# A change to a kernel

A Trainium2 kernel in Tile. Each change is traced through the code before it is run; then its result is given, and at the end why.

## The inputs

From the reference program:

~~~python
kernel_name = 'mk_flamingo_gated_d1_seqx_r2_ee6b0b'
~~~

The reference program's inputs, by name, type and shape:

~~~text
x: float32 [32, 100, 512]
ctx_1024: float32 [32, 722, 512]
mask_BxS2_bk1: bool [32, 722]
g_xattn: float32 [1]
g_ffn: float32 [1]
L0_xattn_W: float32 [512, 512]
L0_xattn_final_v: float32 [1, 512]
L0_ffn_clip_x: float32 [1]
L0_ffn_clip_down: float32 [1]
L0_ffn_w_gate: float32 [1408, 512]
L0_ffn_w_up: float32 [1408, 512]
L0_ffn_w_down: float32 [512, 1408]
~~~

## The kernel

This version passes the check below.

~~~python
import math
from contextlib import ExitStack
from functools import partial
import concourse.bass as bass
import concourse.tile as tile
from concourse import mybir
from concourse.masks import make_identity
from concourse._compat import with_exitstack
F32 = mybir.dt.float32
F32R = mybir.dt.float32r
BF16 = mybir.dt.bfloat16
I32 = mybir.dt.int32
U8 = mybir.dt.uint8
AF = mybir.ActivationFunctionType
ALU = mybir.AluOpType
AX = mybir.AxisListType
PSUM = bass.MemoryType.PSUM
P = 128
B, S, D = 32, 100, 512
S2 = 722
NL = 4
FF = 1408
NFC = D // P
NIC = FF // P
GB = 4
NG = B // GB
NP = B // 2
TB = GB * S
NT = B * S
NTT = NT // P
LN_EPS = 1e-5
QMAX = 127.0
MAGIC = 12582912.0
MASKED = -1e30
def _plan():
    order = [r for g in range(NG) for r in (g, B // 2 - 1 - g, B // 2 + g, B - 1 - g)]
    caps = []
    for r in order:
        u = (B - r) / (B + 1)
        c = S2 // 4 * (u + 0.75 * math.sqrt(u * (1.0 - u) / (B + 2))) + 1.0
        caps.append(min(S2 // 4, 2 * math.ceil(c / 2)))
    return order, caps
ORDER, CAPS = _plan()
NKG = [sum(CAPS[g * GB : (g + 1) * GB]) for g in range(NG)]
KMAX = max(CAPS)
NX = 16
def first_key(i):
    return sum(CAPS[i // GB * GB : i])
class Common:
    def __init__(self, nc, **kw):
        self.nc = nc
        self.__dict__.update(kw)
    def ln_stats(self, pool, src, mv, b):
        nc = self.nc
        st = pool.tile([S, nc.vector.BN_STATS_DIM], F32, tag="bnst", name=f"bnst{b}")
        nc.vector.bn_stats(st, src)
        nc.vector.bn_aggr(mv[:, b, :], st)
    def ln_rstd(self, mv, rstd, b0, n):
        nc, sl = self.nc, slice(b0, b0 + n)
        nc.gpsimd.tensor_scalar(rstd[:, sl], mv[:, sl, 1], LN_EPS, 1.0, ALU.add, ALU.mult)
        nc.gpsimd.tensor_tensor(rstd[:, sl], rstd[:, sl], self.nhalf[:, :n], ALU.pow)
    def ln_apply(self, dst, src, mv, rstd, b):
        self.nc.vector.tensor_scalar(dst, src, mv[:, b, 0:1], rstd[:, b : b + 1], ALU.subtract, ALU.mult)
    def weight_tile(self, pool, ps, src, row0, width, scale_col, dst):
        nc = self.nc
        pieces = [(c, min(D, width - c)) for c in range(0, width, D)]
        name = f"{dst.name}_{row0}"
        ws, wqs, inv = {}, {}, {}
        def load(k):
            c, n = pieces[k]
            ws[k] = pool.tile([P, n], F32, tag="wnat", bufs=4, name=f"wn_{name}_{c}")
            nc.sync.dma_start(out=ws[k], in_=src[row0 : row0 + P, c : c + n])
        def scale():
            big = pool.tile([P, len(pieces)], F32, tag="wbig", name=f"wb_{name}")
            for k in range(len(pieces)):
                nc.vector.tensor_reduce(big[:, k : k + 1], ws[k], AX.X, ALU.max, apply_absolute_value=True)
            if len(pieces) > 1:
                nc.vector.tensor_reduce(big[:, 0:1], big, AX.X, ALU.max)
            nc.vector.tensor_scalar_mul(scale_col, big[:, 0:1], 1.0 / QMAX)
            inv[0] = pool.tile([P, 1], F32, tag="winv", name=f"wi_{name}")
            nc.vector.reciprocal(inv[0], scale_col)
        def quantise(k):
            c, n = pieces[k]
            w = ws.pop(k)
            wqs[k] = pool.tile([P, n], BF16, tag="wq", bufs=4, name=f"wq_{name}_{c}")
            nc.gpsimd.tensor_scalar(w, w, inv[0], MAGIC, ALU.mult, ALU.add)
            nc.gpsimd.tensor_scalar(wqs[k], w, -MAGIC, 1.0, ALU.add, ALU.mult)
        def transpose(k):
            c0, m = pieces[k][0] // P, pieces[k][1] // P
            wq = wqs.pop(k)
            tp = ps.tile([P, m, P], BF16, tag="misc", name=f"wtp_{name}_{c0}")
            for c in range(m):
                nc.tensor.transpose(tp[:, c, :], wq[:, c * P : (c + 1) * P], self.identb)
            nc.scalar.copy(dst[:, c0 : c0 + m, row0 : row0 + P], tp)
        return load, scale, [(partial(quantise, k), partial(transpose, k)) for k in range(len(pieces))]
    def x2_prep(self, pool, ps, xn, i):
        nc = self.nc
        tp = ps.tile([P, NFC, S], F32, tag="misc", name=f"x2tp{i}")
        for c in range(NFC):
            nc.tensor.transpose(tp[:, c, :], xn[:, c * P : (c + 1) * P], self.ident[:S, :S])
        t = pool.tile([P, NFC * S], F32, tag="xs2", name=f"xs2_{i}")
        tp = tp.rearrange("p c s -> p (c s)")
        nc.scalar.copy(t, tp)
        nc.vector.tensor_reduce(self.amax[:, i : i + 1], tp, AX.X, ALU.max, apply_absolute_value=True)
        return lambda: nc.sync.dma_start(out=self.xn2_dram[bass.ds(self.batch(i), 1)].rearrange("o p n -> p (o n)"), in_=t)
    def weight_work(self):
        c = self
        work = [(c.w_gate, i * P, D, c.sg[:, i : i + 1], c.wgT) for i in range(NIC)]
        work += [(c.w_up, i * P, D, c.su[:, i : i + 1], c.wuT) for i in range(NIC)]
        work += [(c.w_down, i * P, FF, c.sd[:, i : i + 1], c.wdT) for i in range(NFC)]
        return work
def general_attention(tc, cm):
    nc = tc.nc
    KC = (S2 + P - 1) // P
    KLAST = S2 - (KC - 1) * P
    NFULL = (KC - 1) * P
    HALVES = ((0, 362), (362, 360))
    with ExitStack() as es:
        p2 = es.enter_context(tc.tile_pool(name="gp2", bufs=2))
        ps_k = es.enter_context(tc.tile_pool(name="gps_k", bufs=2, space=PSUM))
        ps_1 = es.enter_context(tc.tile_pool(name="gps_1", bufs=1, space=PSUM))
        wT = p2.tile([P, NFC, D], F32, name="wT", bufs=1)
        nc.sync.dma_start(out=wT, in_=cm.w_t.rearrange("(c p) h -> p c h", p=P))
        ctxT, vnat, msk, qT, kT, prob, pv, sums = ({} for _ in range(8))
        xr = cm.xr
        def load_x(g):
            for i in range(g * GB, (g + 1) * GB):
                cm.load_x(i)
        def load_ctx(b):
            v = cm.batch(b)
            c = p2.tile([P, S2 * NFC], F32, tag="ctxT", name=f"gctxT{b}")
            nc.sync.dma_start(out=c, in_=cm.ctx_t[bass.ds(v, 1)].rearrange("o p n -> p (o n)"))
            m = p2.tile([S, S2], U8, tag="mask", name=f"gmask{b}")
            nc.sync.dma_start(out=m, in_=cm.mask[bass.ds(v, 1), :].to_broadcast([S, S2]))
            t = p2.tile([P, KC, D], F32, tag="vnat", name=f"gvnat{b}")
            nc.sync.dma_start(out=t[:, : KC - 1, :],
                              in_=cm.ctx_nat[bass.ds(v, 1), :NFULL, :].rearrange("o (c p) d -> p (o c) d", p=P))
            nc.sync.dma_start(out=t[:KLAST, KC - 1, :],
                              in_=cm.ctx_nat[bass.ds(v, 1), NFULL:, :].rearrange("o p d -> p (o d)"))
            ctxT[b], msk[b], vnat[b] = c.rearrange("p (k c e) -> p k c e", c=NFC, e=2), m, t
        def ln1(g):
            for j in range(GB):
                cm.ln_stats(p2, xr[g * GB + j], cm.mv1, g * GB + j)
            cm.ln_rstd(cm.mv1, cm.rstd1, g * GB, GB)
        def ln2(g):
            cm.ln_rstd(cm.mv2, cm.rstd2, g * GB, GB)
            for j in range(GB):
                b = g * GB + j
                cm.ln_apply(xr[b], xr[b], cm.mv2, cm.rstd2, b)
                cm.x2_prep(p2, ps_1, xr[b], b)()
        def q_pair(pr):
            xnT = p2.tile([P, NFC, 2 * S], F32, tag="xnT", name=f"gxnT{pr}", bufs=1)
            for j in range(2):
                b = 2 * pr + j
                xn = p2.tile([S, D], F32, tag="xn", name=f"gxn{b}")
                cm.ln_apply(xn, xr[b], cm.mv1, cm.rstd1, b)
                tp = ps_1.tile([P, NFC, S], F32, tag="misc", name=f"gxtp{b}")
                for c in range(NFC):
                    nc.tensor.transpose(tp[:, c, :], xn[:, c * P : (c + 1) * P], cm.ident[:S, :S])
                nc.scalar.copy(xnT[:, :, j * S : (j + 1) * S], tp)
            q = p2.tile([P, NL, 2 * S], F32, tag="qT", name=f"gqT{pr}")
            for lp in range(NL // 2):
                qp = ps_1.tile([P, 2, 2 * S], F32, tag="misc", name=f"gqp{pr}_{lp}")
                for k in range(2):
                    l = 2 * lp + k
                    for c in range(NFC):
                        nc.tensor.matmul(qp[:, k, :], wT[:, c, l * P : (l + 1) * P], xnT[:, c, :],
                                         start=(c == 0), stop=(c == NFC - 1))
                for k in range(2):
                    l = 2 * lp + k
                    nc.vector.tensor_scalar(q[:, l, :], qp[:, k, :], 0.0, cm.fv[:, l : l + 1], ALU.max, ALU.mult)
            qT[pr] = q
        def k_proj(b, l):
            k = p2.tile([P, S2], F32, tag="kT", name=f"gkT{b}_{l}", bufs=3)
            for k0, n in HALVES:
                kp = ps_k.tile([P, n], F32, tag="kp", name=f"gkp{b}_{l}_{k0}")
                for c in range(NFC):
                    nc.tensor.matmul(kp, wT[:, c, l * P : (l + 1) * P],
                                     ctxT[b][:, k0 // 2 : (k0 + n) // 2, c, :],
                                     start=(c == 0), stop=(c == NFC - 1))
                if k0 == 0:
                    nc.scalar.activation(k[:, :n], kp, AF.Relu)
                else:
                    nc.vector.tensor_scalar_max(k[:, k0:], kp, 0.0)
            kT[b, l] = k
        def scores(b, l):
            k, pr = kT.pop((b, l)), b // 2
            sp = ps_1.tile([S, 2, 512], F32, tag="sc", name=f"gsc{b}_{l}")
            e = p2.tile([S, S2], F32, tag="prob", name=f"gprob{b}_{l}", bufs=3)
            for a, (k0, n) in enumerate(HALVES):
                nc.tensor.matmul(sp[:, a, :n], qT[pr][:, l, (b % 2) * S : (b % 2 + 1) * S], k[:, k0 : k0 + n],
                                 start=True, stop=True)
            for a, (k0, n) in enumerate(HALVES):
                nc.vector.scalar_tensor_tensor(e[:, k0 : k0 + n], msk[b][:, k0 : k0 + n], MASKED, sp[:, a, :n],
                                               ALU.mult, ALU.add)
            nmax = p2.tile([S, 1], F32, tag="nmax", name=f"gnmax{b}_{l}")
            nc.vector.tensor_reduce(nmax, e, AX.X, ALU.max, negate=True)
            if l == 0:
                sums[b] = p2.tile([S, NL], F32, tag="sums", name=f"gsums{b}")
            nc.scalar.activation(e, e, AF.Exp, bias=nmax, accum_out=sums[b][:, l : l + 1])
            prob[b, l] = e
        def prob_t(b, l):
            e = prob.pop((b, l))
            tp = ps_1.tile([P, 2, 512], F32, tag="pT", name=f"gpT{b}_{l}")
            eT = p2.tile([P, KC, S], F32, tag="eT", name=f"geT{b}_{l}")
            for c in range(KC - 1):
                nc.tensor.transpose(tp[:, 0, c * S : (c + 1) * S], e[:, c * P : (c + 1) * P], cm.ident[:S, :S])
            nc.tensor.transpose(tp[:KLAST, 1, :S], e[:, (KC - 1) * P :], cm.ident[:S, :S])
            nc.vector.tensor_copy(eT[:, : KC - 1, :].rearrange("p c s -> p (c s)"), tp[:, 0, : (KC - 1) * S])
            nc.scalar.copy(eT[:KLAST, KC - 1, :], tp[:KLAST, 1, :S])
            return eT
        def attend(b, l, eT):
            if l == 0:
                pv[b] = ps_1.tile([S, D], F32, tag="pv", name=f"gpv{b}")
            cols = slice(l * P, (l + 1) * P)
            for c in range(KC):
                kc = P if c < KC - 1 else KLAST
                nc.tensor.matmul(pv[b][:, cols], eT[:kc, c, :], vnat[b][:kc, c, cols],
                                 start=(c == 0), stop=(c == KC - 1))
            if l == NL - 1:
                r = p2.tile([S, NL], F32, tag="r", name=f"gr{b}")
                nc.vector.reciprocal(r, sums.pop(b))
                nc.vector.tensor_scalar_mul(r, r, cm.tanh_x[:S])
                for ll in range(NL):
                    cols = slice(ll * P, (ll + 1) * P)
                    nc.vector.scalar_tensor_tensor(xr[b][:, cols], pv[b][:, cols], r[:, ll : ll + 1], xr[b][:, cols],
                                                   ALU.mult, ALU.add)
                nc.sync.dma_start(out=cm.x2_dram[bass.ds(cm.batch(b), 1)].rearrange("o s d -> s (o d)"), in_=xr[b])
                cm.ln_stats(p2, xr[b], cm.mv2, b)
        weights = cm.weight_work()
        load_ctx(0)
        load_x(1)
        load_ctx(1)
        ln1(0)
        ln1(1)
        steps = [(b, l) for b in range(B) for l in range(NL)]
        n = len(steps)
        for i in range(n + 2):
            if i < n:
                b, l = steps[i]
                k_proj(b, l)
                if i == 0:
                    q_pair(0)
            eT = prob_t(*steps[i - 2]) if i >= 2 else None
            if 1 <= i <= n:
                scores(*steps[i - 1])
            if i >= 2:
                pb, pl = steps[i - 2]
                attend(pb, pl, eT)
                if pl == NL - 1:
                    if pb + 2 < B:
                        load_ctx(pb + 2)
                    if pb % GB == GB - 1:
                        g = pb // GB
                        ln2(g)
                        if g + 2 < NG:
                            load_x(g + 2)
                            ln1(g + 2)
            if i < n:
                if b % 2 == 1 and l == 1 and b // 2 + 1 < B // 2:
                    q_pair(b // 2 + 1)
                elif weights and b >= 2:
                    load, scale, parts = cm.weight_tile(p2, ps_1, *weights.pop(0))
                    for k in range(len(parts)):
                        load(k)
                    scale()
                    for part in parts:
                        for step in part:
                            step()
        assert not weights
def short_attention(tc, cm):
    nc = tc.nc
    with ExitStack() as es:
        p2 = es.enter_context(tc.tile_pool(name="w2", bufs=2))
        ps = es.enter_context(tc.tile_pool(name="wps", bufs=2, space=PSUM))
        nmask = p2.tile([B, KMAX], BF16, name="nmask", bufs=1)
        cH, cL, xn1, xT, qT, kT, val, prob, xn2, store, bias = ({} for _ in range(11))
        xr = cm.xr
        def load_ctx(g):
            for i in range(g * GB, (g + 1) * GB):
                cm.load_ctx(i)
        def load_v(i):
            v, val[i] = cm.batch(i), []
            for c in range(chunks(i)):
                t = p2.tile([P, D], F32, tag="v", name=f"v{i}_{c}", bufs=11)
                k0 = S2 - (chunks(i) - c) * P
                nc.sync.dma_start(out=t, in_=cm.ctx_nat[bass.ds(v, 1), k0 : k0 + P, :].rearrange("o p d -> p (o d)"))
                val[i].append(t)
        def chunks(i):
            return (CAPS[i] + P - 1) // P
        def split_ctx(g, each=False):
            cH[g] = p2.tile([P, NFC, NKG[g]], F32R, tag="cH", name=f"cH{g}", bufs=1)
            cL[g] = p2.tile([P, NFC, NKG[g]], F32R, tag="cL", name=f"cL{g}", bufs=1)
            pieces = [(first_key(i), CAPS[i]) for i in range(g * GB, (g + 1) * GB)] if each else [(0, NKG[g])]
            for k0, n in pieces:
                r = cm.raw[:, k0 * NFC : (k0 + n) * NFC].rearrange("p (k c e) -> p c k e", c=NFC, e=2)
                H, L = (t[g][:, :, k0 : k0 + n].rearrange("p c (k e) -> p c k e", e=2) for t in (cH, cL))
                nc.scalar.copy(H, r)
                nc.vector.tensor_tensor(L, r, H.bitcast(F32), ALU.subtract)
        def normalise(dst, src, mv, rstd, i):
            nb = p2.tile([S, 1], F32, tag="nb", name=f"nb_{dst.name}", bufs=3)
            nc.vector.scalar_tensor_tensor(nb, mv[:, i, 0:1], -1.0, rstd[:, i : i + 1], ALU.mult, ALU.mult)
            nc.scalar.activation(dst, src, AF.Identity, bias=nb, scale=rstd[:, i : i + 1])
        def ln1(i, n):
            for k in range(i, i + n):
                cm.ln_stats(p2, xr[k], cm.mv1, k)
            cm.ln_rstd(cm.mv1, cm.rstd1, i, n)
        def x_apply(i):
            xn1[i] = p2.tile([S, D], F32, tag="xn", name=f"xn{i}")
            normalise(xn1[i], xr[i], cm.mv1, cm.rstd1, i)
        def x_prep(i):
            g, j = i // GB, i % GB
            if j == 0:
                xT[g] = tuple(p2.tile([P, NFC, TB], F32R, tag=f"xT{n}", name=f"xT{n}{g}", bufs=1) for n in "HL")
            xn = xn1.pop(i)
            tp = ps.tile([P, NFC, S], F32, tag="misc", name=f"xtp{i}")
            for c in range(NFC):
                nc.tensor.transpose(tp[:, c, :], xn[:, c * P : (c + 1) * P], cm.ident[:S, :S])
            H, L = (t[:, :, j * S : (j + 1) * S] for t in xT[g])
            nc.scalar.copy(H, tp)
            nc.vector.tensor_tensor(L, tp, H.bitcast(F32), ALU.subtract)
        def project(dst, l, H, L):
            cols = slice(l * P, (l + 1) * P)
            terms = [(w, t, c) for w, t in ((cm.wH, H), (cm.wL, H), (cm.wH, L)) for c in range(NFC)]
            for n, (w, t, c) in enumerate(terms):
                nc.tensor.matmul(dst, w[:, c, cols], t[:, c, :], start=(n == 0), stop=(n == len(terms) - 1))
        def q_proj(g, l):
            if l == 0:
                qT[g] = p2.tile([P, NL, TB], F32, tag="qT", name=f"qT{g}")
            qp = ps.tile([P, TB], F32, tag="kp", name=f"qp{g}_{l}")
            project(qp, l, *xT[g])
            nc.vector.tensor_scalar(qT[g][:, l, :], qp, 0.0, cm.fv[:, l : l + 1], ALU.max, ALU.mult)
        def k_proj(g, l):
            if l == 0:
                kT[g] = p2.tile([P, NL, NKG[g]], F32, tag="kT", name=f"kT{g}")
            kp = ps.tile([P, NKG[g]], F32, tag="kp", name=f"kp{g}_{l}")
            project(kp, l, cH[g], cL[g])
            nc.scalar.activation(kT[g][:, l, :], kp, AF.Relu)
        units = [(i, h0, NL // chunks(i)) for i in range(B) for h0 in range(0, NL, NL // chunks(i))]
        of_group = [[n for n, u in enumerate(units) if u[0] // GB == g] for g in range(NG)]
        def scores(n):
            i, h0, nh = units[n]
            g, j, c = i // GB, i % GB, CAPS[i]
            w, k0 = chunks(i) * P, first_key(i)
            sp = ps.tile([S, nh, w], F32, tag="sc", name=f"sc{n}")
            nc.tensor.matmul(sp[:, :, :c], cm.pick[:, i : i + 1].to_broadcast([B, S]),
                             nmask[:, KMAX - c :].rearrange("b (o k) -> b o k", o=1).to_broadcast([B, nh, c]),
                             start=True, stop=False)
            for h in range(nh):
                nc.tensor.matmul(sp[:, h, :c], qT[g][:, h0 + h, j * S : (j + 1) * S], kT[g][:, h0 + h, k0 : k0 + c],
                                 start=False, stop=(h == nh - 1))
            e = p2.tile([S, nh, w], F32, tag="e", name=f"e{n}", bufs=3)
            if c < w:
                nc.gpsimd.memset(e[:, :, : w - c], 0.0)
            nmax = p2.tile([S, nh], F32, tag="nmax", name=f"nmax{n}")
            nc.vector.tensor_reduce(nmax, sp[:, :, :c], AX.X, ALU.max, negate=True)
            sums = p2.tile([S, nh], F32, tag="sums", name=f"sums{n}", bufs=3)
            for h in range(nh):
                nc.scalar.activation(e[:, h, w - c :], sp[:, h, :c], AF.Exp, bias=nmax[:, h : h + 1],
                                     accum_out=sums[:, h : h + 1])
            prob[n] = e, sums
        def prob_t(n):
            e, sums = prob[n]
            e = e.rearrange("s h k -> s (h k)")
            tp = ps.tile([P, 4, S], F32, tag="pT", name=f"pT{n}", bufs=1)
            for c in range(4):
                nc.tensor.transpose(tp[:, c, :], e[:, c * P : (c + 1) * P], cm.ident[:S, :S])
            eT = p2.tile([P, 4, S], F32, tag="eT", name=f"eT{n}")
            nc.scalar.copy(eT, tp)
            r = p2.tile([S, units[n][2], 1], F32, tag="r", name=f"r{n}")
            nc.vector.reciprocal(r[:, :, 0], sums)
            nc.vector.tensor_scalar_mul(r, r, cm.tanh_x[:S])
            prob[n] = eT, r
        def attend(n):
            i, h0, nh = units[n]
            eT, r = prob.pop(n)
            m = chunks(i)
            pv = ps.tile([S, nh, P], F32, tag="pv", name=f"pv{n}", bufs=1)
            for h in range(nh):
                cols = slice((h0 + h) * P, (h0 + h + 1) * P)
                for c in range(m):
                    nc.tensor.matmul(pv[:, h, :], eT[:, h * m + c, :], val[i][c][:, cols],
                                     start=(c == 0), stop=(c == m - 1))
            t = p2.tile([S, nh, P], F32, tag="av", name=f"av{n}")
            nc.vector.tensor_tensor(t, pv, r.to_broadcast([S, nh, P]), ALU.mult)
            xs = xr[i][:, h0 * P : (h0 + nh) * P]
            nc.gpsimd.tensor_tensor(xs, xs, t.rearrange("s h d -> s (h d)"), ALU.add)
        def ln2(i):
            cm.ln_stats(p2, xr[i], cm.mv2, i)
            cm.ln_rstd(cm.mv2, cm.rstd2, i, 1)
        def x2_apply(i):
            xn2[i] = p2.tile([S, D], F32, tag="xn2", name=f"xn2_{i}")
            normalise(xn2[i], xr[i], cm.mv2, cm.rstd2, i)
        def x2_prep(i):
            store[i] = cm.x2_prep(p2, ps, xn2.pop(i), i)
        def store_x2(i):
            nc.sync.dma_start(out=cm.x2_dram[bass.ds(cm.batch(i), 1)].rearrange("o s d -> s (o d)"), in_=xr[i])
        def store_xn2(i):
            store.pop(i)()
        ev = []
        def at(time, fn, *a):
            ev.append((time, len(ev), fn, a))
        nc.vector.tensor_scalar_mul(nmask, cm.mrow[:, S2 - KMAX :], MASKED)
        at(-2.0, split_ctx, 0, True)
        for g in range(NG):
            t0 = 8.0 * g
            for l in range(NL):
                at(t0 + (4.5 if g == 0 else 0.5) + l, q_proj, g, l)
                at(t0 + (0.5 if g == 0 else 4.5) + l, k_proj, g, l)
            for j in range(GB):
                i = g * GB + j
                at(t0 + 3.2 + 1.6 * j, load_v, i)
                if g > 0:
                    at(t0 - 11.8 + 2 * j, cm.load_x, i)
                if j % 2 == 0:
                    at(t0 - 6.0 + 1.5 * j, ln1, i, 2)
                at(t0 - (1.2 if g == 1 else 5.0) + (0.3 if g == 1 else 1) * j, x_apply, i)
                at(t0 - (0.45 if g == 1 else 3.9) + (0.25 if g == 1 else 1) * j, x_prep, i)
            if g > 0:
                at(t0 + 0.1, split_ctx, g)
                at(t0 - 6.0, load_ctx, g)
            nu = len(of_group[g])
            for k, n in enumerate(of_group[g]):
                t = t0 + 8.05 + 8.0 * k / nu
                at(t, scores, n)
                at(t + 1.4, prob_t, n)
                at(t + 2.4, attend, n)
                if k + 1 == nu or units[of_group[g][k + 1]][0] != units[n][0]:
                    i = units[n][0]
                    at(t + 3.3, ln2, i)
                    at(t + 4.0, x2_apply, i)
                    at(t + 4.9, x2_prep, i)
                    at(t + 4.4, store_x2, i)
                    at(t + 5.6, store_xn2, i)
        work = cm.weight_work()
        pieces = sum((w[2] + D - 1) // D for w in work)
        t = 1.0
        for w in work:
            load, scale, steps = cm.weight_tile(p2, ps, *w)
            dt = 57.0 / pieces
            for k in range(len(steps)):
                at(t + k * dt, load, k)
            last = t + (len(steps) - 1) * dt
            at(last + 1.2, scale)
            for k, (quantise, transpose) in enumerate(steps):
                at(last + 1.6 + k * dt, quantise)
                at(last + 3.4 + k * dt, transpose)
            t += len(steps) * dt
        for _, _, fn, a in sorted(ev, key=lambda e: e[:2]):
            fn(*a)
@with_exitstack
def gated_xattn_ffn(ctx: ExitStack, tc: tile.TileContext, x, ctx_nat, ctx_t, mask, plan, g_xattn, g_ffn,
                    w_t, final_v, clip_x, clip_down, w_gate, w_up, w_down, out):
    nc = tc.nc
    const = ctx.enter_context(tc.tile_pool(name="const", bufs=1))
    dram = ctx.enter_context(tc.tile_pool(name="dram", bufs=1, space=bass.MemoryType.DRAM))
    x2_dram = dram.tile([B, S, D], F32, name="x2d", tag="x2d")
    xn2_dram = dram.tile([B, P, NFC * S], F32, name="xn2d", tag="xn2d")
    es_w = ExitStack()
    wgu = es_w.enter_context(tc.tile_pool(name="wgu", bufs=1, side="right"))
    wgT = wgu.tile([P, NFC, FF], BF16, name="wgT")
    wuT = wgu.tile([P, NFC, FF], BF16, name="wuT")
    wdT = const.tile([P, NIC, D], BF16, name="wdT")
    sg = const.tile([P, NIC], F32, name="sg")
    su = const.tile([P, NIC], F32, name="su")
    sd = const.tile([P, NFC], F32, name="sd")
    es_a = ExitStack()
    apool = es_a.enter_context(tc.tile_pool(name="att", bufs=1, side="right"))
    mrow = apool.tile([B, S2], U8, name="mrow")
    nc.sync.dma_start(out=mrow, in_=mask)
    pl = const.tile([B, 2 * B + 2], F32, name="plan")
    nc.scalar.dma_start(out=pl, in_=plan)
    place, caps, index, tie = pl[:, :B], pl[0:1, B : 2 * B], pl[:, 2 * B : 2 * B + 1], pl[:, 2 * B + 1 :]
    es_s = ExitStack()
    start = es_s.enter_context(tc.tile_pool(name="start", bufs=1))
    wT = start.tile([P, NFC, D], F32, name="wT")
    for l in range(NL):
        nc.scalar.dma_start(out=wT[:, :, l * P : (l + 1) * P],
                            in_=w_t[:, l * P : (l + 1) * P].rearrange("(c p) h -> p c h", p=P))
    back = start.tile([B, S2], F32, name="back")
    nc.gpsimd.iota(back, [[-1, S2]], base=S2, channel_multiplier=0, allow_small_or_imprecise_dtypes=True)
    ident = const.tile([P, P], F32, name="ident")
    make_identity(nc, ident)
    ones = const.tile([P, P], F32, name="ones")
    nc.vector.memset(ones, 1.0)
    keys = apool.tile([B, 1], F32, name="keys")
    nc.vector.scalar_tensor_tensor(back, mrow, 0.0, back, ALU.is_equal, ALU.mult)
    nc.vector.tensor_reduce(keys, back, AX.X, ALU.max)
    skey = apool.tile([B, 1], F32, name="skey")
    nc.vector.tensor_scalar(skey, keys, float(B), tie, ALU.mult, ALU.add)
    diag = apool.tile([B, B], F32, name="diag")
    nc.vector.tensor_scalar_mul(diag, ident[:B, :B], skey)
    perm = const.tile([1, B], I32, name="perm")
    fits = apool.tile([1, B], F32, name="fits")
    flag = apool.tile([1, 1], I32, name="flag")
    pick = apool.tile([B, B], BF16, name="pick")
    with tc.tile_pool(name="ps_0", bufs=1, space=PSUM) as ps_0:
        krow = ps_0.tile([B, B], F32, name="krow")
        nc.tensor.matmul(krow, ones[:B, :B], diag, start=True, stop=True)
        nc.vector.tensor_scalar(diag, krow, skey, None, ALU.is_gt)
        rank = apool.tile([B, 1], F32, name="rank")
        nc.vector.tensor_reduce(rank, diag, AX.X, ALU.add)
        nc.vector.tensor_scalar(diag, place, rank, None, ALU.is_equal)
        row = ps_0.tile([1, 2, B], F32, name="row")
        nc.tensor.matmul(row[:, 0, :], index, diag, start=True, stop=True)
        nc.tensor.matmul(row[:, 1, :], keys, diag, start=True, stop=True)
        nc.vector.tensor_copy(perm, row[:, 0, :])
        nc.vector.tensor_tensor(fits, row[:, 1, :], caps, ALU.is_le)
        nc.vector.scalar_tensor_tensor(fits, row[:, 1, :], 1.0, fits, ALU.is_ge, ALU.mult)
        nc.vector.tensor_reduce(flag, fits, AX.X, ALU.min)
    nc.vector.tensor_copy(pick, diag)
    regs = {}
    def batch(i):
        if i not in regs:
            regs[i] = nc.values_load(perm[0:1, i : i + 1], engines=[mybir.EngineType.SP], min_val=0, max_val=B - 1,
                                     skip_runtime_bounds_check_because="a batch's index, by its rank")
        return regs[i]
    raw_ctx = apool.tile([P, max(NKG) * NFC], F32, name="raw_ctx")
    xtiles = [apool.tile([S, D], F32, name=f"x{n}") for n in range(NX)]
    xr = {i: xtiles[i % NX] for i in range(B)}
    def load_ctx(i):
        k0, n = first_key(i) * NFC, CAPS[i] * NFC
        nc.sync.dma_start(out=raw_ctx[:, k0 : k0 + n],
                          in_=ctx_t[bass.ds(batch(i), 1), :, S2 * NFC - n :].rearrange("o p n -> p (o n)"))
    def load_x(i):
        nc.sync.dma_start(out=xr[i], in_=x[bass.ds(batch(i), 1)].rearrange("o p d -> p (o d)"))
    for i in range(GB):
        load_ctx(i)
    for i in range(GB):
        load_x(i)
    wH = apool.tile([P, NFC, D], F32R, name="wH")
    wL = apool.tile([P, NFC, D], F32R, name="wL")
    for l in range(NL):
        cols = slice(l * P, (l + 1) * P)
        nc.scalar.copy(wH[:, :, cols], wT[:, :, cols])
        nc.vector.tensor_tensor(wL[:, :, cols], wT[:, :, cols], wH[:, :, cols].bitcast(F32), ALU.subtract)
    es_s.close()
    identb = const.tile([P, P], BF16, name="identb")
    nc.vector.tensor_copy(identb, ident)
    nmagic = const.tile([P, 1], F32, name="nmagic")
    nc.gpsimd.memset(nmagic, -MAGIC)
    pmagic = const.tile([P, 1], F32, name="pmagic")
    nc.gpsimd.memset(pmagic, MAGIC)
    nhalf = const.tile([S, GB], F32, name="nhalf")
    nc.gpsimd.memset(nhalf, -0.5)
    amax = const.tile([P, B], F32, name="amax")
    raw = const.tile([P, 4], F32, name="raw")
    for j, src in enumerate((g_xattn, g_ffn, clip_x, clip_down)):
        nc.gpsimd.dma_start(out=raw[:, j : j + 1], in_=src.rearrange("(o n) -> o n", o=1).to_broadcast([P, 1]))
    act = const.tile([P, 4], F32, name="act")
    nc.scalar.activation(act[:, 2:4], raw[:, 2:4], AF.Sigmoid)
    nc.scalar.activation(act[:, 0:2], raw[:, 0:2], AF.Tanh)
    tanh_x, tanh_f, sig_x, sig_d = (act[:, j : j + 1] for j in range(4))
    fv = const.tile([P, NL], F32, name="fv")
    nc.gpsimd.dma_start(out=fv, in_=final_v)
    mv1 = apool.tile([S, B, 2], F32, name="mv1")
    rstd1 = apool.tile([S, B], F32, name="rstd1")
    mv2 = apool.tile([S, B, 2], F32, name="mv2")
    rstd2 = apool.tile([S, B], F32, name="rstd2")
    cm = Common(nc, ident=ident, identb=identb, nhalf=nhalf, amax=amax, tanh_x=tanh_x, fv=fv, xr=xr, w_t=w_t, wH=wH, wL=wL,
                mv1=mv1, rstd1=rstd1, mv2=mv2, rstd2=rstd2, x2_dram=x2_dram, xn2_dram=xn2_dram,
                w_gate=w_gate, w_up=w_up, w_down=w_down, wgT=wgT, wuT=wuT, wdT=wdT, sg=sg, su=su, sd=sd,
                batch=batch, load_x=load_x, load_ctx=load_ctx, raw=raw_ctx, ctx_nat=ctx_nat, ctx_t=ctx_t, mask=mask, mrow=mrow, pick=pick)
    ok = nc.values_load(flag[0:1, 0:1], min_val=0, max_val=1,
                        skip_runtime_bounds_check_because="the least of zeros and ones")
    first = dict(regs)
    with tc.If(ok == 1, preferred_fallthrough_block=True) as cond:
        short_attention(tc, cm)
    with cond.Else():
        regs.clear()
        regs.update(first)
        general_attention(tc, cm)
    es_a.close()
    small = ctx.enter_context(tc.tile_pool(name="small", bufs=1))
    def global_scale(pool, ps, parts, sig, name):
        mx = pool.tile([P, 1], F32, name=f"mx_{name}")
        nc.vector.tensor_reduce(mx, parts, AX.X, ALU.max)
        row = ps.tile([1, P], F32, name=f"row_{name}", tag="gs", bufs=1)
        nc.tensor.transpose(row, mx, ident)
        gm = pool.tile([1, 1], F32, name=f"gm_{name}")
        nc.vector.tensor_reduce(gm, row, AX.X, ALU.max)
        col = ps.tile([P, 1], F32, name=f"col_{name}", tag="gs", bufs=1)
        nc.tensor.matmul(col, ones[0:1, :], gm, start=True, stop=True)
        sc = pool.tile([P, 1], F32, name=f"sc_{name}")
        nc.vector.tensor_scalar(sc, col, sig, 1.0 / QMAX, ALU.mult, ALU.mult)
        inv = pool.tile([P, 1], F32, name=f"inv_{name}")
        nc.vector.reciprocal(inv, sc)
        return sc, inv
    hpool = ctx.enter_context(tc.tile_pool(name="h", bufs=1))
    h = hpool.tile([P, NIC, NT], F32, name="h")
    hmax = small.tile([P, NG * NIC], F32, name="hmax")
    with tc.tile_pool(name="ffn", bufs=2) as fp, tc.tile_pool(name="ps_f", bufs=3, space=PSUM) as ps_f:
        xs, xq = {}, {}
        def load(g):
            xs[g] = fp.tile([P, GB, NFC, S], F32, name=f"xs{g}", tag="xs")
            nc.sync.dma_start(out=xs[g], in_=xn2_dram[g * GB : (g + 1) * GB].rearrange("j p (c s) -> p j c s", c=NFC))
        def quantise_x(g, parts):
            xq[g] = fp.tile([P, GB, NFC, S], BF16, name=f"xq{g}", tag="xq")
            n = NFC // parts
            for c in range(0, NFC, n):
                t, q = xs[g][:, :, c : c + n, :], xq[g][:, :, c : c + n, :]
                nc.scalar.activation(t, t, AF.Identity, bias=pmagic, scale=sx_inv)
                nc.vector.tensor_scalar(t, t, MAGIC + QMAX, MAGIC - QMAX - 1.0, ALU.min, ALU.max)
                if parts > 1:
                    nc.vector.tensor_scalar(q, t, MAGIC, None, ALU.subtract)
                else:
                    nc.gpsimd.tensor_scalar(q, t, -MAGIC, 1.0, ALU.add, ALU.mult)
        load(0)
        load(1)
        sx, sx_inv = global_scale(small, ps_f, amax, sig_x, "x")
        sgx = small.tile([P, NIC], F32, name="sgx")
        sux = small.tile([P, NIC], F32, name="sux")
        quantise_x(0, NFC)
        nc.vector.tensor_scalar_mul(sgx, sg, sx)
        nc.vector.tensor_scalar_mul(sux, su, sx)
        for g in range(NG):
            for i in range(NIC):
                gp = ps_f.tile([P, TB], F32, name=f"gp{g}_{i}", tag="gp")
                up = ps_f.tile([P, TB], F32, name=f"up{g}_{i}", tag="up")
                for dst, w in ((gp, wgT), (up, wuT)):
                    for c in range(NFC):
                        nc.tensor.matmul(dst, w[:, c, i * P : (i + 1) * P], xq[g][:, :, c, :],
                                         start=(c == 0), stop=(c == NFC - 1))
                hs = h[:, i, g * TB : (g + 1) * TB]
                sl = fp.tile([P, TB], F32, name=f"sl{g}_{i}", tag="sl")
                nc.scalar.activation(sl, gp, AF.Silu, scale=sgx[:, i : i + 1])
                nc.vector.scalar_tensor_tensor(hs, up, sux[:, i : i + 1], sl, ALU.mult, ALU.mult)
                nc.vector.tensor_reduce(hmax[:, g * NIC + i : g * NIC + i + 1], hs, AX.X, ALU.max,
                                        apply_absolute_value=True)
                if i == 2 and g + 1 < NG:
                    quantise_x(g + 1, 1)
                if i == 4 and g + 2 < NG:
                    load(g + 2)
    es_w.close()
    with tc.tile_pool(name="o", bufs=4) as op, tc.tile_pool(name="ps_o", bufs=4, space=PSUM) as ps_o:
        sdp = ps_o.tile([P, D], F32, name="sdp", tag="sdp", bufs=1)
        for c in range(NFC):
            dg = op.tile([P, P], F32, name=f"dg{c}", tag="dg")
            nc.gpsimd.tensor_scalar(dg, ident, sd[:, c : c + 1], 1.0, ALU.mult, ALU.mult)
            nc.tensor.matmul(sdp[:, c * P : (c + 1) * P], ones, dg, start=True, stop=True)
        sh, sh_inv = global_scale(small, ps_o, hmax, sig_d, "h")
        shf = small.tile([P, 1], F32, name="shf")
        oscale = small.tile([P, D], F32, name="oscale")
        x2 = {}
        def load2(t):
            x2[t] = op.tile([P, D], F32, name=f"x2_{t}", tag="x2")
            nc.sync.dma_start(out=x2[t], in_=x2_dram.rearrange("b s d -> (b s) d")[t * P : (t + 1) * P, :])
        for t in range(3):
            load2(t)
        for t in range(NTT):
            hs = h[:, :, t * P : (t + 1) * P]
            hq = op.tile([P, NIC, P], BF16, name=f"hq{t}", tag="hq", bufs=3)
            nc.vector.tensor_scalar(hs, hs, sh_inv, MAGIC, ALU.mult, ALU.add)
            nc.vector.tensor_scalar(hs, hs, MAGIC + QMAX, MAGIC - QMAX - 1.0, ALU.min, ALU.max)
            nc.scalar.activation(hq, hs, AF.Identity, bias=nmagic)
            if t == 0:
                nc.vector.tensor_scalar_mul(shf, sh, tanh_f)
                nc.vector.tensor_scalar_mul(oscale, sdp, shf)
            if t + 3 < NTT:
                load2(t + 3)
            o = ps_o.tile([P, D], F32, name=f"o{t}", tag="o", bufs=3)
            for i in range(NIC):
                nc.tensor.matmul(o, hq[:, i, :], wdT[:, i, :], start=(i == 0), stop=(i == NIC - 1))
            os = op.tile([P, D], F32, name=f"os{t}", tag="os")
            nc.vector.tensor_tensor(os, o, oscale, ALU.mult)
            nc.gpsimd.tensor_tensor(os, os, x2.pop(t), ALU.add)
            nc.sync.dma_start(out=out[t * P : (t + 1) * P, :], in_=os)
def kernel(**inputs):
    import numpy as np
    import concourse.bacc as bacc
    from concourse.bass_utils import run_bass_kernel_spmd
    a = {k: np.asarray(v) for k, v in inputs.items()}
    arrays = {
        "x": a["x"],
        "ctx_nat": a["ctx_1024"],
        "ctx_t": a["ctx_1024"].reshape(B, S2 // 2, 2, NFC, P).transpose(0, 4, 1, 3, 2).reshape(B, P, S2 * NFC),
        "mask": a["mask_BxS2_bk1"],
        "plan": np.stack([np.array(ORDER + CAPS + [b, B - 1 - b], np.float32) for b in range(B)]),
        "g_xattn": a["g_xattn"],
        "g_ffn": a["g_ffn"],
        "w_t": a["L0_xattn_W"].T,
        "final_v": a["L0_xattn_final_v"].reshape(NL, P).T,
        "clip_x": a["L0_ffn_clip_x"],
        "clip_down": a["L0_ffn_clip_down"],
        "w_gate": a["L0_ffn_w_gate"],
        "w_up": a["L0_ffn_w_up"],
        "w_down": a["L0_ffn_w_down"],
    }
    nc = bacc.Bacc("TRN2", target_bir_lowering=False, num_devices=1)
    feeds, args = {}, []
    for name, v in arrays.items():
        v = np.ascontiguousarray(v)
        feeds[f"in_{name}_dram"] = v
        args.append(nc.dram_tensor(f"in_{name}_dram", v.shape, mybir.dt.from_np(v.dtype), kind="ExternalInput").ap())
    args.append(nc.dram_tensor("out_0_dram", (NT, D), F32, kind="ExternalOutput").ap())
    with tile.TileContext(nc) as tc:
        gated_xattn_ffn(tc, *args)
    r = run_bass_kernel_spmd(nc, [feeds], core_ids=[0])
    return r.results[0]["out_0_dram"].reshape(B, S, D)
~~~

## The check

Each version is built for the chip and then run in the instruction-level simulator with its race detector on. The run must end, and the outputs must be finite and agree with the reference within bounds. A version can fail by a data race, a semaphore race, a deadlock, NaN or inf, wrong values, a read of memory that it has not written, or a refusal by the build. The simulator fills memory that was never written with NaN and refuses most reads of bytes that still belong to an earlier tile. Tile gives a tile its slot at its first write; tiles of one tag take their slots in the order in which the code first writes them, while other ready work may be reordered; a deadlock over slots is found when the kernel is built. The race detector takes semaphore waits and drains, with what follows from them, as order. Queue order serves between TensorE's matmuls and transposes, except in the row-tile case below; on another engine it does not order a compute instruction's write after an earlier compute instruction's read, whatever the distance. It also counts as data races, when nothing orders them, two engines on one PSUM bank and 32-partition quadrant, reads included; two matmuls from different row tiles of one tiling mode into one bank and quadrant; and two Pool instructions in which different Q7 cores both read or both write the same 16 partitions, the cores being counted from each operand's start partition. A wait on an engine's compute instruction covers its earlier compute instructions. Most reads of SBUF or PSUM bytes last written under another tensor's name are refused, padding included.

## Change 1, to the kernel above

~~~diff
--- before.py
+++ after.py
@@ -1,6 +1,8 @@
 import math
 from contextlib import ExitStack
 from functools import partial
+from heapq import heapify, heappop, heappush
+from types import GeneratorType
 import concourse.bass as bass
 import concourse.tile as tile
 from concourse import mybir
@@ -44,6 +46,27 @@
 NKG = [sum(CAPS[g * GB : (g + 1) * GB]) for g in range(NG)]
 KMAX = max(CAPS)
 NX = 16
+def run_events(events):
+    heap = list(events)
+    heapify(heap)
+    n = len(heap)
+    while heap:
+        time, _, fn = heappop(heap)
+        gen = fn()
+        if not isinstance(gen, GeneratorType):
+            continue
+        delay = next(gen, None)
+        if delay is not None:
+            heappush(heap, (time + delay, n, partial(resumed, gen)))
+            n += 1
+def resumed(gen):
+    return gen
+def finished(gen):
+    while True:
+        try:
+            next(gen)
+        except StopIteration as end:
+            return end.value
 def first_key(i):
     return sum(CAPS[i // GB * GB : i])
 class Common:
@@ -91,6 +114,7 @@
             tp = ps.tile([P, m, P], BF16, tag="misc", name=f"wtp_{name}_{c0}")
             for c in range(m):
                 nc.tensor.transpose(tp[:, c, :], wq[:, c * P : (c + 1) * P], self.identb)
+            yield 0.1
             nc.scalar.copy(dst[:, c0 : c0 + m, row0 : row0 + P], tp)
         return load, scale, [(partial(quantise, k), partial(transpose, k)) for k in range(len(pieces))]
     def x2_prep(self, pool, ps, xn, i):
@@ -100,6 +124,7 @@
             nc.tensor.transpose(tp[:, c, :], xn[:, c * P : (c + 1) * P], self.ident[:S, :S])
         t = pool.tile([P, NFC * S], F32, tag="xs2", name=f"xs2_{i}")
         tp = tp.rearrange("p c s -> p (c s)")
+        yield 0.1
         nc.scalar.copy(t, tp)
         nc.vector.tensor_reduce(self.amax[:, i : i + 1], tp, AX.X, ALU.max, apply_absolute_value=True)
         return lambda: nc.sync.dma_start(out=self.xn2_dram[bass.ds(self.batch(i), 1)].rearrange("o p n -> p (o n)"), in_=t)
@@ -147,7 +172,7 @@
             for j in range(GB):
                 b = g * GB + j
                 cm.ln_apply(xr[b], xr[b], cm.mv2, cm.rstd2, b)
-                cm.x2_prep(p2, ps_1, xr[b], b)()
+                finished(cm.x2_prep(p2, ps_1, xr[b], b))()
         def q_pair(pr):
             xnT = p2.tile([P, NFC, 2 * S], F32, tag="xnT", name=f"gxnT{pr}", bufs=1)
             for j in range(2):
@@ -264,9 +289,9 @@
                     for k in range(len(parts)):
                         load(k)
                     scale()
-                    for part in parts:
-                        for step in part:
-                            step()
+                    for quantise, transpose in parts:
+                        quantise()
+                        finished(transpose())
         assert not weights
 def short_attention(tc, cm):
     nc = tc.nc
@@ -296,18 +321,21 @@
                 r = cm.raw[:, k0 * NFC : (k0 + n) * NFC].rearrange("p (k c e) -> p c k e", c=NFC, e=2)
                 H, L = (t[g][:, :, k0 : k0 + n].rearrange("p c (k e) -> p c k e", e=2) for t in (cH, cL))
                 nc.scalar.copy(H, r)
+                yield 0.1 if each else 0.4
                 nc.vector.tensor_tensor(L, r, H.bitcast(F32), ALU.subtract)
         def normalise(dst, src, mv, rstd, i):
             nb = p2.tile([S, 1], F32, tag="nb", name=f"nb_{dst.name}", bufs=3)
             nc.vector.scalar_tensor_tensor(nb, mv[:, i, 0:1], -1.0, rstd[:, i : i + 1], ALU.mult, ALU.mult)
+            yield 0.05
             nc.scalar.activation(dst, src, AF.Identity, bias=nb, scale=rstd[:, i : i + 1])
         def ln1(i, n):
             for k in range(i, i + n):
                 cm.ln_stats(p2, xr[k], cm.mv1, k)
+                yield 0.2
             cm.ln_rstd(cm.mv1, cm.rstd1, i, n)
         def x_apply(i):
             xn1[i] = p2.tile([S, D], F32, tag="xn", name=f"xn{i}")
-            normalise(xn1[i], xr[i], cm.mv1, cm.rstd1, i)
+            yield from normalise(xn1[i], xr[i], cm.mv1, cm.rstd1, i)
         def x_prep(i):
             g, j = i // GB, i % GB
             if j == 0:
@@ -317,7 +345,9 @@
             for c in range(NFC):
                 nc.tensor.transpose(tp[:, c, :], xn[:, c * P : (c + 1) * P], cm.ident[:S, :S])
             H, L = (t[:, :, j * S : (j + 1) * S] for t in xT[g])
+            yield 0.12
             nc.scalar.copy(H, tp)
+            yield 0.12
             nc.vector.tensor_tensor(L, tp, H.bitcast(F32), ALU.subtract)
         def project(dst, l, H, L):
             cols = slice(l * P, (l + 1) * P)
@@ -329,12 +359,14 @@
                 qT[g] = p2.tile([P, NL, TB], F32, tag="qT", name=f"qT{g}")
             qp = ps.tile([P, TB], F32, tag="kp", name=f"qp{g}_{l}")
             project(qp, l, *xT[g])
+            yield 0.6
             nc.vector.tensor_scalar(qT[g][:, l, :], qp, 0.0, cm.fv[:, l : l + 1], ALU.max, ALU.mult)
         def k_proj(g, l):
             if l == 0:
                 kT[g] = p2.tile([P, NL, NKG[g]], F32, tag="kT", name=f"kT{g}")
             kp = ps.tile([P, NKG[g]], F32, tag="kp", name=f"kp{g}_{l}")
             project(kp, l, cH[g], cL[g])
+            yield 0.6
             nc.scalar.activation(kT[g][:, l, :], kp, AF.Relu)
         units = [(i, h0, NL // chunks(i)) for i in range(B) for h0 in range(0, NL, NL // chunks(i))]
         of_group = [[n for n, u in enumerate(units) if u[0] // GB == g] for g in range(NG)]
@@ -352,8 +384,10 @@
             e = p2.tile([S, nh, w], F32, tag="e", name=f"e{n}", bufs=3)
             if c < w:
                 nc.gpsimd.memset(e[:, :, : w - c], 0.0)
+            yield 0.25
             nmax = p2.tile([S, nh], F32, tag="nmax", name=f"nmax{n}")
             nc.vector.tensor_reduce(nmax, sp[:, :, :c], AX.X, ALU.max, negate=True)
+            yield 0.12
             sums = p2.tile([S, nh], F32, tag="sums", name=f"sums{n}", bufs=3)
             for h in range(nh):
                 nc.scalar.activation(e[:, h, w - c :], sp[:, h, :c], AF.Exp, bias=nmax[:, h : h + 1],
@@ -366,6 +400,7 @@
             for c in range(4):
                 nc.tensor.transpose(tp[:, c, :], e[:, c * P : (c + 1) * P], cm.ident[:S, :S])
             eT = p2.tile([P, 4, S], F32, tag="eT", name=f"eT{n}")
+            yield 0.1
             nc.scalar.copy(eT, tp)
             r = p2.tile([S, units[n][2], 1], F32, tag="r", name=f"r{n}")
             nc.vector.reciprocal(r[:, :, 0], sums)
@@ -381,25 +416,28 @@
                 for c in range(m):
                     nc.tensor.matmul(pv[:, h, :], eT[:, h * m + c, :], val[i][c][:, cols],
                                      start=(c == 0), stop=(c == m - 1))
+            yield 0.25
             t = p2.tile([S, nh, P], F32, tag="av", name=f"av{n}")
             nc.vector.tensor_tensor(t, pv, r.to_broadcast([S, nh, P]), ALU.mult)
+            yield 0.18
             xs = xr[i][:, h0 * P : (h0 + nh) * P]
             nc.gpsimd.tensor_tensor(xs, xs, t.rearrange("s h d -> s (h d)"), ALU.add)
         def ln2(i):
             cm.ln_stats(p2, xr[i], cm.mv2, i)
+            yield 0.2
             cm.ln_rstd(cm.mv2, cm.rstd2, i, 1)
         def x2_apply(i):
             xn2[i] = p2.tile([S, D], F32, tag="xn2", name=f"xn2_{i}")
-            normalise(xn2[i], xr[i], cm.mv2, cm.rstd2, i)
+            yield from normalise(xn2[i], xr[i], cm.mv2, cm.rstd2, i)
         def x2_prep(i):
-            store[i] = cm.x2_prep(p2, ps, xn2.pop(i), i)
+            store[i] = yield from cm.x2_prep(p2, ps, xn2.pop(i), i)
         def store_x2(i):
             nc.sync.dma_start(out=cm.x2_dram[bass.ds(cm.batch(i), 1)].rearrange("o s d -> s (o d)"), in_=xr[i])
         def store_xn2(i):
             store.pop(i)()
         ev = []
         def at(time, fn, *a):
-            ev.append((time, len(ev), fn, a))
+            ev.append((time, len(ev), partial(fn, *a)))
         nc.vector.tensor_scalar_mul(nmask, cm.mrow[:, S2 - KMAX :], MASKED)
         at(-2.0, split_ctx, 0, True)
         for g in range(NG):
@@ -413,7 +451,7 @@
                 if g > 0:
                     at(t0 - 11.8 + 2 * j, cm.load_x, i)
                 if j % 2 == 0:
-                    at(t0 - 6.0 + 1.5 * j, ln1, i, 2)
+                    at(t0 - 6.2 + 1.3 * j, ln1, i, 2)
                 at(t0 - (1.2 if g == 1 else 5.0) + (0.3 if g == 1 else 1) * j, x_apply, i)
                 at(t0 - (0.45 if g == 1 else 3.9) + (0.25 if g == 1 else 1) * j, x_prep, i)
             if g > 0:
@@ -446,8 +484,8 @@
                 at(last + 1.6 + k * dt, quantise)
                 at(last + 3.4 + k * dt, transpose)
             t += len(steps) * dt
-        for _, _, fn, a in sorted(ev, key=lambda e: e[:2]):
-            fn(*a)
+        with tc.manual_schedule():
+            run_events(ev)
 @with_exitstack
 def gated_xattn_ffn(ctx: ExitStack, tc: tile.TileContext, x, ctx_nat, ctx_t, mask, plan, g_xattn, g_ffn,
                     w_t, final_v, clip_x, clip_down, w_gate, w_up, w_down, out):
~~~

### Trace

**Step 1. The hunks, in order.**
- Imports and `run_events`, `resumed`, `finished`: a heap on `(time, n)`; `yield d` resumes a generator at `time + d`.
- `transpose`, `Common.x2_prep`: 0.1 between the transposes into tag `misc` and the copy out.
- General path: the same calls, drained by `finished`.
- `split_ctx`: the `cL` write trails `cH` by 0.1 or 0.4.
- `normalise`, `ln1`, `x_apply`: delays 0.05 and 0.2; `nb`, `xn`, `mv1`, `rstd1`.
- `x_prep`: `xTH` at +0.12, `xTL` at +0.24.
- `q_proj`, `k_proj`: `qT`, `kT` written 0.6 after the matmuls into `kp`.
- `scores`: `nmax` at +0.25; Exp and `prob[n]` at +0.37.
- `prob_t` +0.1; `attend` +0.25 and +0.43; `ln2` +0.2; `x2_apply`, `x2_prep` use `yield from`.
- `at` stores a `partial`; `ln1` moves to `t0 - 6.2 + 1.3 * j`; events run inside `tc.manual_schedule()`.

**Step 2. Does the heap trace every piece?** New indices start at `len(heap)`, so no tie reaches a `partial`. Each `yield` gives a number, so a generator is pushed again until it ends. `finished` returns `end.value`, the store lambda, so the general path keeps its old trace order. The body of `manual_schedule` is left out.

**Step 3. Is `rstd1` written before `x_apply` reads it?** For j=0 the stats run at t0−6.2 and t0−6.0 and `ln_rstd` at t0−5.8; `x_apply` j=0 is at t0−5.0. For j=2 the stats run at t0−3.6 and t0−3.4 and `ln_rstd` at t0−3.2; `x_apply` j=2 is at t0−3.0. `load_x` for j=1 is at t0−9.8 and for j=3 at t0−5.8, both ahead of their stats. The moved time `1.3 * j` closes this with 0.2 to spare.

**Step 4. Are `cH` and `cL` complete before `k_proj`?** For g=0 the four pieces end at −1.6, and `k_proj` starts at 0.5. For g≥1 `cL` is written at t0+0.5 and `k_proj` starts at t0+4.5. `load_ctx(g)` overwrites `raw` at t0−6.0, after the previous subtract at t0−7.5 (−1.6 against 2.0 for g=1). The one-slot tags are last read by `k_proj(g-1, 3)` at t0−0.5 or earlier, before the new copy at t0+0.1.

**Step 5. Is `xT[g]` complete before `q_proj(g, 0)`?** `project` reads `t[:, c, :]`, all TB = 400 columns, and its last four terms are `(cm.wH, L)`.
- g=0: `x_prep(3)` starts at −0.9 and ends at −0.66; `q_proj` is at 4.5.
- g=2 to 7: the last `L` write is at t0−0.66; `q_proj` is at t0+0.5.
- g=1: `t0 - 0.45 + 0.25 * j` gives 7.55, 7.80, 8.05, 8.30. The `H` copies fall at 7.67, 7.92, 8.17, 8.42 and the `L` subtracts at 7.79, 8.04, 8.29, 8.54. `q_proj(1, 0)` is at `t0 + 0.5` = 8.5.

The heap pops 8.5 before 8.54. So the matmuls of `qp1_0` are traced before `nc.vector.tensor_tensor(L, tp, H.bitcast(F32), ALU.subtract)` of `x_prep(7)`, which writes columns 300 to 399 of `xTL1`. Dependencies follow trace order, so that write waits for the read instead of feeding it. Tag `xTL` has `bufs=1`: `xTL1` took the slot at 7.79, and columns 300 to 399 were last written under `xTL0` by `x_prep(3)`. In the passing version `x_prep(7)` ran whole at 8.30. The ninth matmul of `qp1_0` now reads bytes of an earlier tile.

**Step 6. Do `scores` read `qT` or `kT` heads too early?** Head 3 is evacuated at t0+7.5+0.6 = t0+8.1 (`qT` for g=0, `kT` otherwise), and the group's first `scores` is at t0+8.05. Its batch has rank r=g. For r=0, c = 180·0.9917+1 = 179.5, cap 180; for r=7, c = 180·0.8127+1 = 147.3, cap 148. Both exceed 128, so `chunks` is 2 and `nh` is 2: heads 0 and 1 only. Heads 2 and 3 come at least 8/6 = 1.33 later, past t0+8.1.

**Step 7. The chain after `scores` at time t.** `prob[n]` is set at t+0.37 and read at t+1.4; `eT` and `r` are written at t+1.5 and read from t+2.4. The add into `xs` is at t+2.83, `ln2` stats at t+3.3, `rstd2` at t+3.5, `x2_apply` at t+4.0 to 4.05, `x2_prep` at t+4.9, `store[i]` at t+5.0, `store_xn2` at t+5.6. Every producer is traced ahead of its reader. `xr` reuse: `load_x(i+16)` is at t0+20.2+2j, while the latest `store_x2` of the group is near t0+19.1.

**Step 8. Can a slot wait form a cycle, even if each engine keeps trace order?**
- `xn` (2 slots), g=1: `xn6` is written at 7.45 on ScalarE and needs `xn4`, freed by the transposes at 7.55. Those need a `misc` slot; the earlier weight transpose at 6.08 (dt = 57/34 = 1.676) was copied out at 6.18. The matmuls at 7.5 take the `kp` slot freed at 6.1. Nothing there needs ScalarE after 7.45.
- `xn7` at 7.75 needs `xn5`, freed by the transposes at 7.80. With `wtp` at 7.753 in the other slot, `xtp5` needs the slot of `xtp4`, freed by the subtract at 7.79, which needs the copy at 7.67, ahead of 7.75 on ScalarE.
- `xTH1` at 7.67 follows the last read of `xT[0]` at 7.5.
- `kp` is taken every 1.0 and freed after 0.6; `sc` after 0.37; `pT` after 0.1; `pv` after 0.25; units are at least 1.33 apart.
- `misc` later: `x_prep` falls at 4.1, 5.1, 6.1, 7.1 modulo 8; the nearest `x2_prep` is at 6.28, and its readers at 6.38 come after the subtract at 6.34.
- The late write of step 5 waits on matmuls whose inputs were all traced earlier.

No cycle appears in these tags.

**Step 9. Engines, memory and space.** No instruction, operand, tag or `bufs` is added, so legality and the SBUF and PSUM totals stand as before. ScalarE and VectorE both read `tp` in `x_prep` and `x2_prep`; the Trainium skill, "PSUM — Partial Sum Buffer", counts two engines on one bank and quadrant as a collision, reads included. In `x_prep` the subtract depends on `H`, which orders the pair. In `x2_prep` both reads are of one tile, which Tile serialises by bank.

**Step 10. Weighing.** The read in step 5 is fixed by trace order and occurs on every schedule once `ok == 1` selects `short_attention`; the printed inputs do not show the mask, and the caps are laid out for that path. The slot checks show no cycle for the build to refuse first. The stale low part would also disturb `qT[1]` head 0, but the refusal of the read comes earlier. The forecast is a refused read of `xTL1` columns 300 to 399, still held by `xTL0`, in `q_proj(1, 0)`.

Verdict before the run: it reads memory that it has not written, or goes out of bounds (chance of passing: 6 in 100).

### Result

The version read memory that it had not written, or went out of bounds.

~~~text
RuntimeError: Attempt to read data for sbuf tensor xTL1_512 (id: 106) accessed memory that's potentially conflicting with
  - xTL0_230 (line 342, id: 65)
~~~

## Trying a fix

Step 5 found this fault: the message's `xTL1_512` (id 106) is read while bytes still belong to `xTL0_230` (line 342, id 65). The repair must trace `q_proj(1, 0)` after the subtract at 8.54; moving only group 1's projections leaves `x_prep` and its slots alone.

~~~diff
--- before.py
+++ after.py
@@ -444,5 +444,5 @@
             t0 = 8.0 * g
             for l in range(NL):
-                at(t0 + (4.5 if g == 0 else 0.5) + l, q_proj, g, l)
+                at(t0 + (4.5 if g == 0 else 0.6 if g == 1 else 0.5) + l, q_proj, g, l)
                 at(t0 + (0.5 if g == 0 else 4.5) + l, k_proj, g, l)
             for j in range(GB):
~~~

`q_proj(1, 0)` moves to 8.6, after the write at 8.54, so the read waits for all 400 columns. The last read of `xT[1]` is at 11.6, before `xTH2` is written at 12.22; the last `kp` evacuation is at 12.2, before `k_proj(1, 0)` at 12.5. No space is added. The remaining risk is a later fault that the refused read hid, such as a race or another early read in the steady groups. Chance of passing: 85 in 100.

The patched version passed the check.

The pass confirms that tracing `q_proj(1, 0)` at 8.6, after the subtract at 8.54, ends the refused read, and that no second fault shows; the patched version was not run on a chip. The patch cures the order. It gives up 0.1 of event time for the four `q_proj` calls of group 1 and keeps the delays. In the other groups `q_proj` already follows the last subtract, so no other place needs mending.

## Why change 1 failed

The check's rule decides: most reads of SBUF or PSUM bytes last written under another tensor's name are refused, this matmul's read among them. Before the change `x_prep(7)` was traced whole at 8.30, ahead of `q_proj(1, 0)`, which protected these columns.

By the code a chip would be harmed too: head 0 of `qT[1]` would take the stale low part left by `x_prep(3)`; whether that exceeds the bounds was not run.

The trace in hindsight. Step 5 decided it, and the pass of the patched version bears it out: only the times of group 1's `q_proj` calls were moved.

Steps 2, 5 and 8, and the try, rested on the left-out body of `manual_schedule`, and step 10 on an unprinted mask. The first result settles that `short_attention` ran, since the `xTL` tiles exist only there, and that the build found no slot cycle. Step 8 left the later weight transposes out of its later `misc` check. Its words that the inputs of the matmuls were all traced earlier are wrong for columns 300 to 399 of `xTL1`, as step 5 shows; that no cycle forms still holds. Step 9 named no second fault; the two PSUM reads in `x2_prep` stand unchanged in the patched version, which passes.

To carry over. When a traced function is split by delays in an event schedule, add the delays to its start time and compare the time of each write with that of the first reader of the same bytes for every group, above all a group with special-cased offsets.
